# A change to a kernel

A Trainium2 kernel in raw Bass for eight cores. Each change is traced through the code before it is run; then its result is given, and at the end why.

## The inputs

From the reference program:

~~~python
kernel_name = 'mk_conv_preact_d2_conv_nchw256_b1e158'
_drawn_inputs = setup_inputs
def setup_inputs(seed: int = 0):
    np.random.seed(seed)
    _w = jnp.asarray
    def _rec_inputs():
        import jax
        import jax.numpy as jnp
        _gk = jax.random.key(seed)
        x = -0.000125 + 0.9999 * jax.random.normal(jax.random.fold_in(_gk, 1), (8, 256, 128, 128), jnp.float32)
        return x
    x = _rec_inputs()
    def _L0_conv_setup():
        import jax, jax.numpy as jnp
        import numpy as np
        HEADS = 4
        DIM_HEAD = 32
        EPS = 1e-05
        key = jax.random.key(seed)
        ks = jax.random.split(key, 4)
        B, dim, H, W = (8, 256, 128, 128)
        hidden = HEADS * DIM_HEAD
        x = jax.random.normal(ks[0], (B, dim, H, W), dtype=jnp.float32)
        qkv_w = jax.random.normal(ks[1], (3 * hidden, dim), dtype=jnp.float32) * (1.0 / np.sqrt(dim))
        conv_w = jax.random.normal(ks[2], (dim, hidden), dtype=jnp.float32) * (1.0 / np.sqrt(hidden))
        conv_b = jax.random.normal(ks[3], (dim,), dtype=jnp.float32) * 0.01
        gamma = jnp.ones((dim,), dtype=jnp.float32)
        beta = jnp.zeros((dim,), dtype=jnp.float32)
        return {'x': x, 'qkv_w': qkv_w, 'conv_w': conv_w, 'conv_b': conv_b, 'gamma': gamma, 'beta': beta}
    _L0_conv_all = _L0_conv_setup()
    _L0_conv_in = {k: v for k, v in _L0_conv_all.items() if k in ('qkv_w', 'conv_w', 'conv_b', 'gamma', 'beta', )}
    del _L0_conv_all
    def _L1_conv_setup():
        import jax, jax.numpy as jnp
        import numpy as np
        key = jax.random.key(seed)
        k1, k2, k3, k4 = jax.random.split(key, 4)
        B, C, O, H, W = (32, 256, 256, 56, 56)
        HID = max(C // 16, 8)
        x = jax.random.normal(k1, (B, C, H, W), dtype=jnp.float32)
        w_conv = jax.random.normal(k2, (O, C, 1, 1), dtype=jnp.float32) / np.sqrt(C)
        w_se1 = jax.random.normal(k3, (HID, C), dtype=jnp.float32) / np.sqrt(C)
        w_se_out = jax.random.normal(k4, (O * C, HID), dtype=jnp.float32) / np.sqrt(HID)
        return {'x': x, 'w_conv': w_conv, 'w_se1': w_se1, 'w_se_out': w_se_out}
    _L1_conv_all = _L1_conv_setup()
    _L1_conv_in = {k: v for k, v in _L1_conv_all.items() if k in ('w_conv', 'w_se1', 'w_se_out', )}
    del _L1_conv_all
    return {
        "x": x,
        "L0_conv_qkv_w": _L0_conv_in["qkv_w"],
        "L0_conv_conv_w": _L0_conv_in["conv_w"],
        "L0_conv_conv_b": _L0_conv_in["conv_b"],
        "L0_conv_gamma": _L0_conv_in["gamma"],
        "L0_conv_beta": _L0_conv_in["beta"],
        "L1_conv_w_conv": _L1_conv_in["w_conv"],
        "L1_conv_w_se1": _L1_conv_in["w_se1"],
        "L1_conv_w_se_out": _L1_conv_in["w_se_out"],
    }
def setup_inputs(seed=0):
    import zlib
    import numpy as np
    out = dict(_drawn_inputs(seed))
    spreads = {'L0_conv_gamma': (1.0, 0.6), 'L0_conv_beta': (0.0, 0.1)}
    factors = {'L0_conv_qkv_w': 8.0, 'L0_conv_conv_w': 8.0, 'L0_conv_conv_b': 8.0}
    for name, (base, spread) in spreads.items():
        noise = np.random.default_rng([zlib.crc32(name.encode()), seed]).standard_normal(out[name].shape)
        drawn = base * np.exp(spread * noise) if base else spread * noise
        out[name] = jnp.asarray(drawn.astype(out[name].dtype))
    for name, factor in factors.items():
        out[name] = (out[name] * factor).astype(out[name].dtype)
    return out
~~~

## The kernel

This version passes the check below. Parts that the changes do not touch are left out, as marked.

~~~python
import concourse.bass as bass
from concourse import mybir
from contextlib import ExitStack
F32 = mybir.dt.float32
F32R = mybir.dt.float32r
BF16 = mybir.dt.bfloat16
ALU = mybir.AluOpType
ACT = mybir.ActivationFunctionType
AXX = mybir.AxisListType.X
P = 128
HEADS, DH = 4, 32
HID = HEADS * DH
GC = 8
T = 512
NT = T // P
EPS = 1e-5
BIG = 3.0e38
PARTS = ((0, 0), (0, 1), (1, 0))
def block_program(nc, x, x_tok, qkv_t, conv_t, vecs_in, w1_t, se1_t, se_w, out):
    NCH = x.shape[0]
    NH = x.shape[2]
    N = NCH * T
    C = NH * P
    J = se1_t.shape[2]
    S1C = C + 2
    JS = P // J
    PAIRS = NCH // 2
    pieces = [(c, 2) for c in range(0, NCH - 8, 2)] + [(c, 1) for c in range(NCH - 8, NCH - 1)]
    q_dram = nc.dram_tensor("q_dram", (NCH, P, T), F32, kind="Internal").ap()
    se_dram = nc.dram_tensor("se_dram", (P, J // 2, C), F32, kind="Internal").ap()
    ctx = ExitStack()
    with ctx:
        def sb(name, shape, dtype=F32):
            return ctx.enter_context(nc.sbuf_tensor(name, shape, dtype))
        def sem(name):
            return ctx.enter_context(nc.semaphore(name))
        x_sb = sb("x_sb", [P, NCH, NH, T])
# ... lines 38 to 40 left out
        group = sb("group", [P, P])
        headmask = sb("headmask", [P, P])
        powers = sb("powers", [P, NH])
        wide = sb("wide", [P, NH * 3 * HID + NH * P])
        wT = wide[:, 0:NH * 3 * HID].rearrange("p (h o) -> p h o", h=NH)
        sT = wide[:, NH * 3 * HID:].rearrange("p (h c) -> p h c", h=NH)
        WB = wT[:, :, 0:C]
        wqk = sb("wqk", [P, 2, NH, 2 * HID], F32R)
        MThl = wqk[:, :, :, :].rearrange("p s h o -> p (s h o)")[:, 0:2 * C].rearrange("p (s c) -> p s c", s=2)
        convT = sb("convT", [P, C])
# ... lines 51 to 53 left out
        work = sb("work", [P, 8 * T])
# ... lines 55 to 61 left out
        WS = e_hl[:, :, :, :].rearrange("p t s c -> p (t s c)").rearrange("p (s h o) -> p s h o", s=2, h=NH)
# ... lines 63 to 77 left out
        MT = sb("MT", [P, C])
# ... lines 79 to 84 left out
        MOST = NCH - 10
        SIDE = [MOST + 2 * n for n in range(3)]
        side_mean, side_sq, side_dev, side_dd, side_d = (ctxm[:, n * len(SIDE):(n + 1) * len(SIDE)] for n in range(5))
        side_shift = ctxm[:, 32:34]
        MORE = MOST / (NCH - MOST)
        sm = sb("sm", [P, 22, NH])
        (DEV, SVAR, RR, NB, DELTA, D2, VB, RS, A, TT, CC, SQS, AD, MEAN1, VAR1, DEV1, S1, R1,
         VEC, DD, NM, MR) = (sm[:, n, :] for n in range(22))
        DEVS, D2S, VS = (sm[:, n:n + 2, :] for n in (0, 4, 6))
        pz = bn[:, :, :, :].rearrange("p h c s -> p (h c s)")[:, 0:C]
        spread = pz[:, :].rearrange("p (h c) -> p h c", h=NH)
        bn_rest = bn[:, :, :, :].rearrange("p h c s -> p (h c s)")[:, C:]
        qs = bn_rest[:, 0:NCH]
        qinv = bn_rest[:, NCH:NCH + 2 * NT * HEADS].rearrange("p (u a) -> p u a", u=2)
        DV, NADSQ, ADSQ, DEVSQ, MEANX = NM, SVAR, D2, DEV, VAR1
        hid = convT[:, 0:4]
        sq_cols = [convT[:, 4 + NH * n:4 + NH * (n + 1)] for n in range(PAIRS)]
        se1R = gram[:, :].rearrange("p (h m) -> p h m", h=NH)
        weights = sT[:, 1, :]
        xt_flat = xt_hl[:, :, :].rearrange("p t c -> p (t c)")
        pair_slots = [xhl[:, 0, :, :, :],
                      xt_flat[:, 0:4 * T].rearrange("p (c s n) -> p c s n", c=2, s=2),
                      qhl[:, :, :].rearrange("p c (s n) -> p c s n", s=2)]
        q_pairs = [pair_slots[n % 3] for n in range(PAIRS)]
        raw_slots = [work[:, 2 * w * T:2 * (w + 1) * T].rearrange("p (c n) -> p c n", c=2) for w in (3, 0, 1)]
        raw_slots = [xt[:, 0, :].rearrange("p (c n) -> p c n", c=2), raw_slots[0],
                     xt[:, 1, :].rearrange("p (c n) -> p c n", c=2)] + raw_slots[1:]
        raw_slot = [n % 5 for n in range(PAIRS)]
        raw_use = [raw_slot[:n + 1].count(raw_slot[n]) for n in range(PAIRS)]
        q_raw = [raw_slots[raw_slot[n]] for n in range(PAIRS)]
        scratch = work[:, 4 * T:6 * T].bitcast(BF16).rearrange("p (c n) -> p c n", c=4)
        scratch_last = [wide[:, h * T:(h + 1) * T].bitcast(BF16).rearrange("p (c n) -> p c n", c=2) for h in range(NH)]
        se_0 = work[:, :].rearrange("p (j o) -> p j o", j=J)
        se_1 = [xhl[:, 1, :, :, :].rearrange("p s h n -> p (s h n)").bitcast(F32).rearrange("p (j o) -> p j o", j=J // 2),
                xt[:, :, :].rearrange("p u c -> p (u c)").rearrange("p (j o) -> p j o", j=J // 2)]
        def se_sb(h, j):
            return se_0[:, j, :] if h == 0 else se_1[j // (J // 2)][:, j % (J // 2), :]
        x1_first = xt_flat[:, 0:4 * T].rearrange("p (s h n) -> p s h n", s=2, h=NH)
        PS = ctx.enter_context(nc.psum_tensor("PS", [P, 8, T], F32))
        ps_k = [PS[:, 0, :], PS[:, 7, :]]
        ps_qc, ps_qt, ps_eT, ps_qT = PS[:, 1, :], PS[:, 2, :], PS[:, 3, :], PS[:, 4, :]
        ps_S, ps_gram = PS[:, 5, 0:S1C], PS[:, 6, 0:2 * HID]
        mix_ring = [PS[:, 2 * n:2 * n + 2, :] for n in range(4)]
        ring = [PS[:, n, :] for n in (4, 5, 6, 7)]
        ps_sT, ps_ctx = [PS[:, 3, 0:P], PS[:, 2, 0:P]], PS[:, 3, C:C + P]
        ps_mt, ps_gm = PS[:, 5, 0:C], PS[:, 3, 0:C]
        ps_wb = [PS[:, 2, 0:C], PS[:, 3, 0:C]]
        ps_gmean1, ps_dev1, ps_hid, ps_const = PS[:, 0, 0:NH], PS[:, 0, 8:8 + NH], PS[:, 0, 16:17], PS[:, 0, 24:24 + NH]
        ps_gvar1 = PS[:, 1, 0:NH]
        ps_gmean, ps_gvar = (PS[:, 4, n:n + NH] for n in (0, 8))
        ps_ymean, ps_yvar = PS[:, 4, 64:64 + NH], PS[:, 6, 2 * HID:2 * HID + NH]
        ps_ctxm = PS[:, 7, 0:P]
        ps_qbias, ps_vbias = PS[:, 4, 0:1], PS[:, 0, P:2 * P]
        x_in = [sem(f"x_in{n}") for n in range(len(pieces))]
        x_last = [sem(f"x_last{h}") for h in range(NH)]
        wqk_in, wc_in, w1_in, se1_in, vec_in = (sem(n) for n in ("wqk_in", "wc_in", "w1_in", "se1_in", "vec_in"))
        se_bounced, se_in = sem("se_bounced"), [sem(f"se_in{h}") for h in range(NH)]
        pool_step, consts = sem("pool_step"), sem("consts")
        shift_seen, shift_ready, side_sums, side_ready = (sem(n) for n in ("shift_seen", "shift_ready", "side_sums", "side_ready"))
        xmost_ready, xstat_ready, xmean_ps, xvar_ready, xgvar_ps = (sem(n) for n in ("xmost_ready", "xstat_ready", "xmean_ps", "xvar_ready", "xgvar_ps"))
# ... lines 145 to 155 left out
        q_st = [sem(f"q_st{u}") for u in range(2)]
        sT_ps, sT_act, sT_dve, ctx_ps, ctxm_ready, mt_ps = (
            sem(n) for n in ("sT_ps", "sT_act", "sT_dve", "ctx_ps", "ctxm_ready", "mt_ps"))
        mth_ready, mtl_ready, mt_ready = (sem(n) for n in ("mth_ready", "mtl_ready", "mt_ready"))
        gram_ready, mu_ready, gm_ps, ymean_ps, pz_ready, yvar_ps, yvar_ready, a_ready = (
            sem(n) for n in ("gram_ready", "mu_ready", "gm_ps", "ymean_ps", "pz_ready", "yvar_ps", "yvar_ready", "a_ready"))
        q_in = [sem(f"q_in{n}") for n in range(5)]
        mixh_act, mixh_pool, mixl_ready = (sem(n) for n in ("mixh_act", "mixh_pool", "mixl_ready"))
        ring_full, ring_used, sq_done = sem("ring_full"), sem("ring_used"), sem("sq_done")
        mean1_ready, gmean1_ps, var1_ready, gvar1_ps, gvar1_ready, dev1_ready, vec1_ready = (
            sem(n) for n in ("mean1_ready", "gmean1_ps", "var1_ready", "gvar1_ps", "gvar1_ready", "dev1_ready", "vec1_ready"))
        se1r_ready, hidden_ps, hidden_exp, weights_ready = (sem(n) for n in ("se1r_ready", "hidden_ps", "hidden_exp", "weights_ready"))
        wb_ps, wb_ready, wsh_ready, ws_ready, const_ps = (
            sem(n) for n in ("wb_ps", "wb_ready", "wsh_ready", "ws_ready", "const_ps"))
        x1f_ready, x1h_ready, x1l_pool, x1l_dve, x1_used = (sem(n) for n in ("x1f_ready", "x1h_ready", "x1l_pool", "x1l_dve", "x1_used"))
        stored = sem("stored")
        SE_PIECES = 4
        SE_IN = [16 * 4, 16 * 3]
        MIXED = NH * PAIRS
        LOWS = PAIRS + 1
        WIDE = 5
        SQUARES = PAIRS - WIDE
        block = ctx.enter_context(nc.Block())
        def mix_high_ready(engine, n):
            engine.wait_ge(q_in[raw_slot[n]], 16 * raw_use[n])
            if n >= 3:
                engine.wait_ge(ring_full, NH * (n - 2))
            elif n == 0:
                engine.wait_ge(qc_ps, NCH - 1)
            elif n == 1:
                engine.wait_ge(S_ps, NCH)
            else:
                engine.wait_ge(gram_ps, NCH)
        @block.sync
        def _(sp):
            for n, (c, size) in enumerate(pieces):
                sp.dma_start(x_sb[:, c:c + size, :, :].rearrange("p c h n -> p c (h n)"),
                             x[c:c + size].rearrange("c p h n -> p c (h n)")).then_inc(x_in[n], 16)
                if n == 1:
                    sp.dma_start(wT[:, :, :], qkv_t).then_inc(wqk_in, 16)
            for h in range(NH):
                sp.dma_start(x_sb[:, NCH - 1, h, :], x[NCH - 1, :, h, :]).then_inc(x_last[h], 16)
            def load_tokens(g):
                u = g % 2
                if g >= 2:
                    sp.wait_ge(xtl_ready, g - 1)
                sp.dma_start(xt_v[:, u, :, :], x_tok[g]).then_inc(xt_in[u], 16)
            def spill(g):
                sp.wait_ge(qT_sb, g + 1)
                sp.dma_start(q_dram[g], qT[:, g % 2, :]).then_inc(q_st[g % 2], 16)
            def load_queries(n):
                if n >= 5:
                    sp.wait_ge(mixl_ready, n - 4 + LOWS - PAIRS)
                sp.dma_start(q_raw[n], q_dram[2 * n:2 * n + 2].rearrange("c p n -> p c n"))\
                  .then_inc(q_in[raw_slot[n]], 16)
            def load_se(h, k):
                js = slice(k * (J // SE_PIECES), (k + 1) * (J // SE_PIECES))
                dst = se_0 if h == 0 else xt[:, :, :].rearrange("p u c -> p (u c)").rearrange("p (j o) -> p j o", j=J // 2)
                off = 0 if h == 0 else J // 2
                sp.dma_start(dst[:, js.start - off:js.stop - off, :], se_w[h][:, js, :]).then_inc(se_in[h], 16)
            for h in range(NH):
                sp.wait_ge(x_last[h], 16)
            for g in range(2):
                load_tokens(g)
            sp.dma_start(convT[:, :], conv_t).then_inc(wc_in, 16)
            sp.dma_start(vecs[:, :, :], vecs_in).then_inc(vec_in, 16)
            sp.dma_start(w1T[:, :, :], w1_t).then_inc(w1_in, 16)
# ... lines 223 to 229 left out
            for u in range(2):
                sp.wait_ge(q_st[u], 16 * (NCH // 2 - 2))
            sp.wait_ge(xtl_ready, NCH - 1)
            load_queries(0)
# ... lines 234 to 243 left out
            spill(NCH - 1)
            for u in range(2):
                sp.wait_ge(q_st[u], 16 * (NCH // 2))
            sp.wait_ge(se_bounced, 16)
            sp.wait_ge(qc_ps, NCH)
            for n in range(5, PAIRS):
                load_queries(n)
                if n == 8:
                    sp.dma_start(se_1[0], se_dram).then_inc(se_in[1], 16)
            for low_of, h, k in ((11, 0, 3), (12, 1, 3), (13, 0, 0), (14, 0, 1), (15, 1, 2)):
                sp.wait_ge(mixl_ready, low_of + 1 + LOWS - PAIRS)
                load_se(h, k)
            sp.wait_ge(sq_done, NH * WIDE)
            load_se(0, 2)
            for n in range(NCH):
                if n < NCH - 1:
                    sp.wait_ge(ring_used, MIXED + NH * (n + 1))
                    sp.dma_start(out[n], x_sb[:, n, :, :]).then_inc(stored, 16)
                else:
                    for h in range(NH):
                        sp.wait_ge(ring_used, MIXED + NH * n + h + 1)
                        sp.dma_start(out[n, :, h, :], x_sb[:, n, h, :]).then_inc(stored, 16)
            sp.wait_ge(stored, 16 * (NCH - 1 + NH))
        @block.gpsimd
        def _(pool):
            gp = nc.gpsimd
            steps = [0]
            def step(ins):
                steps[0] += 1
                ins.then_inc(pool_step, 1)
                pool.wait_ge(pool_step, steps[0])
            step(gp.memset(ident[:, :], 0.0))
# ... lines 276 to 295 left out
            pool.sem_inc(shift_ready, 1)
            pool.wait_ge(side_sums, len(SIDE))
            step(gp.tensor_tensor(side_dev, side_mean, bn[:, 1, 0, 1:2].to_broadcast([P, len(SIDE)]), ALU.subtract))
            step(gp.tensor_tensor(side_dd, side_dev, side_dev, ALU.mult))
# ... lines 300 to 306 left out
            def low_tokens(g):
                pool.wait_ge(xth_ready, g + 1)
                gp.tensor_tensor(xt_hl[:, :, S1C:S1C + C], xt_v[:, g % 2, :, :], xt_hl[:, :, 0:C].bitcast(F32),
                                 ALU.subtract).then_inc(xtl_ready, 1)
            low_tokens(0)
            for g in range(NCH):
# ... lines 313 to 320 left out
                gp.tensor_tensor(qhl_tok[:, u, :, 1, :], q_tok[:, u, :, :], qhl_tok[:, u, :, 0, :].bitcast(F32),
                                 ALU.subtract).then_inc(ql_ready, 1)
            def mix_high(n):
                mix_high_ready(pool, n)
                gp.tensor_copy(q_pairs[n][:, :, 0, :], q_raw[n]).then_inc(mixh_pool, 1)
# ... lines 326 to 353 left out
            step(gp.tensor_tensor(CC, CC, vecs[:, 2, :], ALU.add))
            gp.tensor_tensor(MEAN1, CC, MEANX, ALU.add).then_inc(mean1_ready, 1)
            pool.wait_ge(se1_in, 16)
            gp.tensor_copy(se1R[:, :, :].rearrange("p h (j i) -> p (h j) i", i=JS),
                           se1T[:, :, :].rearrange("p h j -> p (h j)")[:, :, None].to_broadcast([P, NH * J, JS])).then_inc(se1r_ready, 1)
            pool.wait_ge(ring_full, NH * (PAIRS - 2))
            step(gp.tensor_copy(x1_first[:, 0, :, :], x_sb[:, 0, :, :]))
            gp.tensor_tensor(x1_first[:, 1, :, :], x_sb[:, 0, :, :], x1_first[:, 0, :, :].bitcast(F32),
                             ALU.subtract).then_inc(x1f_ready, 1)
            pool.wait_ge(gvar1_ready, 1)
            step(gp.tensor_tensor(R1, S1, powers[:, :], ALU.pow))
            gp.tensor_tensor(DV, DEV1, R1, ALU.mult).then_inc(dev1_ready, 1)
            pool.wait_ge(weights_ready, 1)
            def low(n, h):
                pool.wait_ge(x1h_ready, NH * (n - 1) + h + 1)
                b = (n + 1) % 2
                gp.tensor_tensor(xhl[:, b, 1, h, :], x_sb[:, n, h, :], xhl[:, b, 0, h, :].bitcast(F32),
                                 ALU.subtract).then_inc(x1l_pool, 1)
# ... lines 372 to 376 left out
        def _(act):
# ... lines 378 to 382 left out
            def high(g):
                if g >= 2:
                    act.wait_ge(qc_ps, g - 1)
                sc.activation(xhl[:, g % 2, 0, :, :], x_sb[:, g, :, :], ACT.Copy).then_inc(xh_ready, 1)
            act.wait_ge(x_in[0], 16)
            for g in range(2):
                high(g)
            act.wait_ge(shift_ready, 1)
            for n, c in enumerate(SIDE):
                for k in range(2):
                    if c + k < NCH - 8:
                        act.wait_ge(x_in[(c + k) // 2], 16)
                    else:
                        act.wait_ge(x_in[(NCH - 8) // 2 + c + k - (NCH - 8)], 16)
                sc.activation(side_out[:, 2 * n, :, :], x_sb[:, c:c + 2, 1, :], ACT.Copy, scale=1.0 / (2 * T),
                              accum_out=side_mean[:, n:n + 1])
# ... lines 399 to 401 left out
            for w in (1, 0):
                cols = slice(w * HID, (w + 1) * HID)
                for h in range(NH):
                    sc.activation(wqk[:, 0, h, cols], wT[:, h, cols], ACT.Copy, scale=RR[:, h:h + 1]).then_inc(wh_ready, 1)
            def exp_k(g):
                u = g % 2
                act.wait_ge(negmax_ready, g + 1)
                if g >= 2:
                    act.wait_ge(eT_ps, g - 1)
                sc.activation(e_k[:, u, :], ps_k[u], ACT.Exp, bias=shifts[:, (g + 1) % 3, 0:1]).then_inc(ek_ready, 1)
            def rescale(g):
                u = g % 2
                if g >= 2:
                    act.wait_ge(acc_done, g - 1)
                sc.activation(alpha[:, u:u + 1], shifts[:, g % 3, 0:1], ACT.Exp, scale=-1.0,
                              bias=shifts[:, (g + 1) % 3, 0:1]).then_inc(alpha_ready, 1)
            def copy_eT(g):
                act.wait_ge(eT_ps, g + 1)
                if g >= 1:
                    act.wait_ge(S_ps, g)
                sc.activation(e_hl[:, :, 0, :], ps_eT.rearrange("p (t c) -> p t c", t=NT), ACT.Copy).then_inc(eh_ready, 1)
            def high_tokens(g):
                act.wait_ge(xt_in[g % 2], 16 * (g // 2 + 1))
                if g >= 1:
                    act.wait_ge(S_ps, g)
                sc.activation(xt_hl[:, :, 0:C], xt_v[:, g % 2, :, :], ACT.Copy).then_inc(xth_ready, 1)
            def copy_qc(g):
                act.wait_ge(qc_ps, g + 1)
                if g >= 2:
                    act.wait_ge(qt_ps, g - 1)
                sc.activation(qc[:, g % 2, :], ps_qc, ACT.Identity, bias=qbias[:, 0:1]).then_inc(qc_sb, 1)
            def exp_q(g):
                act.wait_ge(q_shift, g + 1)
                sc.activation(q_sb[:, g % 2, :, :], q_sb[:, g % 2, :, :], ACT.Exp).then_inc(q_exp, 1)
            def high_q(g):
                act.wait_ge(qn_ready, g + 1)
                if g >= 2:
                    act.wait_ge(gram_ps, g - 1)
                sc.activation(qhl_tok[:, g % 2, :, 0, :], q_tok[:, g % 2, :, :], ACT.Copy).then_inc(qh_ready, 1)
            def copy_qT(g):
                act.wait_ge(qT_ps, g + 1)
                if g >= 2:
                    act.wait_ge(q_st[g % 2], 16 * (g // 2))
                sc.activation(qT[:, g % 2, :], ps_qT, ACT.Copy, accum_out=qs[:, g:g + 1]).then_inc(qT_sb, 1)
            high_tokens(0)
            act.wait_ge(qbias_ps, 1)
            sc.activation(qbias[:, :], ps_qbias, ACT.Copy).then_inc(qbias_ready, 1)
            for g in range(NCH + 1):
                if g >= 1:
# ... lines 451 to 467 left out
            act.wait_ge(vbias_ps, 1)
            sc.activation(vbias[:, :], ps_vbias, ACT.Copy).then_inc(vbias_ready, 1)
            def mix_high(n):
                mix_high_ready(act, n)
                sc.activation(q_pairs[n][:, :, 0, :], q_raw[n], ACT.Copy).then_inc(mixh_act, 1)
            mix_high(0)
            high_q(NCH - 1)
            act.wait_ge(sT_ps, 1)
            sc.activation(sT[:, 0, :], ps_sT[0], ACT.Copy, scale=RR[:, 0:1]).then_inc(sT_act, 1)
            copy_qT(NCH - 1)
            mix_high(1)
            act.wait_ge(mt_ps, 1)
            sc.activation(MT[:, :], ps_mt, ACT.Copy).then_inc(mt_ready, 1)
            sc.activation(MThl[:, 0, :], ps_mt, ACT.Copy).then_inc(mth_ready, 1)
            def squares(n, h):
                pairs = (2 * n, 2) if n < WIDE else (WIDE + n, 1)
                act.wait_ge(ring_used, NH * (sum(pairs) - 1) + h + 1)
                earlier = NH * n + h - (n > WIDE)
                if earlier >= 1:
                    act.wait_ge(sq_done, earlier)
                sc.activation(scratch if pairs[1] == 2 else scratch_last[h], x_sb[:, 2 * pairs[0]:2 * sum(pairs), h, :], ACT.Square,
                              scale=float(N) ** -0.5, bias=NB[:, h:h + 1], accum_out=sq_cols[n][:, h:h + 1]).then_inc(sq_done, 1)
            mix_high(2)
            mix_high(4)
            for u in range(2):
                act.wait_ge(q_st[u], 16 * (NCH // 2))
            for n in range(SQUARES):
                squares(n, 0)
                if 2 * n + 6 < PAIRS:
                    mix_high(2 * n + 6)
                squares(n, 1)
            def high_mixed(n):
                for h in range(NH):
                    if n == 1:
                        act.wait_ge(ring_full, MIXED)
                    elif n == 2:
                        act.wait_ge(wb_ps, NH)
                    elif h == 0:
                        act.wait_ge(x1_used, n - 2)
                    else:
                        act.wait_ge(ring_full, MIXED + NH * (n - 1))
                    sc.activation(xhl[:, (n + 1) % 2, 0, h, :], x_sb[:, n, h, :], ACT.Copy).then_inc(x1h_ready, 1)
            high_mixed(1)
            act.wait_ge(hidden_ps, 1)
            sc.activation(hid[:, 0:1], ps_hid, ACT.Exp, scale=-1.0).then_inc(hidden_exp, 1)
            for h in range(NH):
                act.wait_ge(wb_ps, h + 1)
                sc.activation(WS[:, 0, h, :], ps_wb[h], ACT.Copy, scale=R1[:, h:h + 1]).then_inc(wsh_ready, 1)
            for n in range(2, NCH):
                high_mixed(n)
        @block.tensor
        def _(pe):
            mm = nc.tensor.matmul
            transpose = nc.tensor.transpose
            pe.wait_ge(consts, 1)
            def warm(n, dst=ps_k[0]):
                for _ in range(n):
                    mm(dst[:, 0:P], ident[:, :], ident[:, :], start=True, stop=True)
            pe.wait_ge(xmost_ready, 1)
            mm(ps_gmean, group[:, :], CC, start=True, stop=False)
            pe.wait_ge(x_in[-1], 16)
            warm(10)
            pe.wait_ge(xstat_ready, 1)
            mm(ps_gmean, group[:, :], mv[:, 1, :, 0], start=False, stop=True).then_inc(xmean_ps, 1)
            warm(3)
            pe.wait_ge(xvar_ready, 1)
            for n in range(2):
                ins = mm(ps_gvar, group[:, :], VS[:, n, :], start=(n == 0), stop=(n == 1))
            ins.then_inc(xgvar_ps, 1)
            def project(dst, g, w):
                n = 0
                for h in range(NH):
                    if g == 0:
                        pe.wait_ge(wh_ready, NH * (1 - w) + h + 1)
                    for a, b in PARTS:
                        if g == 0 and a == 1:
                            pe.wait_ge(wl_ready, NH * (1 - w) + h + 1)
                        last = mm(dst, wqk[:, a, h, w * HID:(w + 1) * HID], xhl[:, g % 2, b, h, :],
                                  start=(n == 0), stop=(n == len(PARTS) * NH - 1))
                        n += 1
                return last
            def product_k(g):
                pe.wait_ge(xl_ready, g + 1)
                if g >= 2:
                    pe.wait_ge(ek_ready, g - 1)
                project(ps_k[g % 2], g, 1).then_inc(k_ps, 1)
            def product_q(g):
                if g >= 1:
                    pe.wait_ge(qc_sb, g)
                project(ps_qc, g, 0).then_inc(qc_ps, 1)
            def tokens_of(dst, src):
                for t in range(NT):
                    last = transpose(dst[:, t * P:(t + 1) * P], src[:, t * P:(t + 1) * P], ident[:, :])
                return last
            def transpose_k(g):
                pe.wait_ge(ek_ready, g + 1)
                if g >= 1:
                    pe.wait_ge(el_ready, g)
                tokens_of(ps_eT, e_k[:, g % 2, :]).then_inc(eT_ps, 1)
            def transpose_q(g):
                pe.wait_ge(qc_sb, g + 1)
                if g >= 1:
                    pe.wait_ge(q_shift, g)
                tokens_of(ps_qt, qc[:, g % 2, :]).then_inc(qt_ps, 1)
            def transpose_back(g):
                pe.wait_ge(qn_ready, g + 1)
                if g >= 1:
                    pe.wait_ge(qT_sb, g)
                for t in range(NT):
                    last = transpose(ps_qT[:, t * P:(t + 1) * P], q_tok[:, g % 2, t, :], ident[:, :])
                last.then_inc(qT_ps, 1)
            def product_S(g):
                pe.wait_ge(el_ready, g + 1)
                pe.wait_ge(xtl_ready, g + 1)
                if g >= 1:
                    pe.wait_ge(acc_done, g)
                for t in range(NT):
                    high, low = xt_hl[:, t, 0:S1C], xt_hl[:, t, S1C:S1C + C]
                    mm(ps_S, e_hl[:, t, 0, :], high, start=(t == 0), stop=False)
                    mm(ps_S[:, 0:C], e_hl[:, t, 0, :], low, start=False, stop=False)
                    last = mm(ps_S, e_hl[:, t, 1, :], high, start=False, stop=(t == NT - 1))
                last.then_inc(S_ps, 1)
            def gram_matrix(g):
                pe.wait_ge(ql_ready, g + 1)
                for t in range(NT):
                    last = mm(ps_gram, qhl_tok[:, g % 2, t, 0, :],
                              qhl_tok[:, g % 2, t, :, :].rearrange("p s c -> p (s c)"),
                              start=(g == 0 and t == 0), stop=(g == NCH - 1 and t == NT - 1))
                last.then_inc(gram_ps, 1)
            warm(6)
            for g in range(NCH):
# ... lines 599 to 642 left out
            pe.wait_ge(ctxm_ready, 1)
            mm(ps_mt, ctxm[:, :], convT[:, :], start=True, stop=True).then_inc(mt_ps, 1)
            def mixed(n):
                pe.wait_ge(mixl_ready, n + 1 if n == 0 else n + 1 + LOWS - PAIRS)
                for h in range(NH):
                    if n >= 2:
                        pe.wait_ge(ring_used, NH * (n - 2) + h + 1)
                    for c in range(2):
                        for m, (a, b) in enumerate(PARTS):
                            last = mm(mix_ring[n % 2 * NH + h][:, c, :], MThl[:, a, h * P:(h + 1) * P],
                                      q_pairs[n][:, c, b, :], start=(m == 0), stop=(m == len(PARTS) - 1))
                    last.then_inc(ring_full, 1)
            pe.wait_ge(qc_sb, NCH)
            pe.wait_ge(q_shift, NCH)
            warm(2)
            pe.wait_ge(mt_ready, 1)
            pe.wait_ge(gram_ready, 1)
            mm(ps_gm, gram_q[:, :], MT[:, :], start=True, stop=True).then_inc(gm_ps, 1)
            pe.wait_ge(mu_ready, 1)
            for h in range(NH):
# ... lines 663 to 668 left out
            for n in range(PAIRS):
# ... lines 670 to 673 left out
                mixed(n)
            pe.wait_ge(mean1_ready, 1)
            pe.wait_ge(ring_used, MIXED - 3)
            mm(ps_gmean1, group[:, :], MEAN1, start=True, stop=True).then_inc(gmean1_ps, 1)
            mm(ps_gvar1, group[:, :], NADSQ, start=True, stop=False)
            pe.wait_ge(w1_in, 16)
            pe.wait_ge(ring_used, MIXED - 2)
            for h in range(NH):
                mm(ps_wb[h], ident[:, :], w1T[:, h, :], start=True, stop=False)
            for n in range(SQUARES):
                if n == SQUARES - 1:
                    pe.wait_ge(vec1_ready, 1)
                    mm(ps_gvar1, group[:, :], DEVSQ, start=False, stop=False)
                    pe.wait_ge(ring_used, MIXED)
                    warm(2, ring[3])
                pe.wait_ge(sq_done, NH * (n + 1))
                ins = mm(ps_gvar1, group[:, :], sq_cols[n], start=False, stop=(n == SQUARES - 1))
            ins.then_inc(gvar1_ps, 1)
            warm(2, ring[3])
            pe.wait_ge(se1r_ready, 1)
            pe.wait_ge(dev1_ready, 1)
            for h in range(NH):
                ins = mm(ps_hid, se1R[:, h, :], DV[:, h:h + 1], start=(h == 0), stop=(h == NH - 1))
            ins.then_inc(hidden_ps, 1)
            warm(1, ring[3])
            pe.wait_ge(weights_ready, 1)
            for h in range(NH):
                pe.wait_ge(se_in[h], SE_IN[h])
                for v in range(P // (4 * JS)):
                    for q in range(4):
                        ins = mm(ps_wb[h][32 * q:32 * (q + 1), :], weights[:, 32 * v:32 * (v + 1)],
                                 se_sb(h, 4 * q + v), start=False, stop=(v == 3))
                ins.then_inc(wb_ps, 1)
            for n in range(NCH):
                parts = x1_first if n == 0 else xhl[:, (n + 1) % 2, :, :, :]
                for o in range(NH):
                    pe.wait_ge(ring_used, MIXED + NH * (n - 2) + o + 1)
                order = [(h, o) for h in range(NH) for o in range(NH)]
                if n == NCH - 1:
                    order.sort(key=lambda ho: ho[1])
                for h, o in order:
                    if n == 0:
                        pe.wait_ge(ws_ready, h + 1)
                        pe.wait_ge(x1f_ready, 1)
                    elif h == 0 or n == 1:
                        pe.wait_ge(x1l_pool, n + (n > 1) + h)
                    else:
                        pe.wait_ge(x1l_dve, n - 1)
                    for m, (a, b) in enumerate(PARTS):
                        last = mm(ring[n % 2 * NH + o], WS[:, a, h, o * P:(o + 1) * P], parts[:, b, h, :],
                                  start=(h == 0 and m == 0), stop=(h == NH - 1 and m == len(PARTS) - 1))
                    if h == NH - 1:
                        last.then_inc(ring_full, 1)
                    elif o == NH - 1 and n > 0:
                        last.then_inc(x1_used, 1)
                if n == 0:
                    pe.wait_ge(wb_ready, NH)
                    for o in range(NH):
                        for h in range(NH):
# ... lines 733 to 736 left out
        def _(dve):
            v_ = nc.vector
            def low(g):
                dve.wait_ge(xh_ready, g + 1)
                v_.tensor_tensor(xhl[:, g % 2, 1, :, :], x_sb[:, g, :, :], xhl[:, g % 2, 0, :, :].bitcast(F32),
                                 ALU.subtract).then_inc(xl_ready, 1)
# ... lines 743 to 750 left out
            for n, (c0, size) in enumerate(pieces):
                dve.wait_ge(x_in[n], 16)
                for c in range(c0, c0 + size):
                    for h in range(NH):
# ... lines 755 to 780 left out
            v_.scalar_tensor_tensor(VS[:, 0, :], D2S[:, 0, :], MORE, TT, ALU.mult, ALU.add)
            v_.tensor_tensor(VS[:, 1, :], D2S[:, 1, :], mv[:, 1, :, 1], ALU.add).then_inc(xvar_ready, 1)
            v_.tensor_tensor(meanx[:, :], CC, mv[:, 1, :, 0], ALU.add)
            dve.drain()
            v_.tensor_scalar(NB, meanx[:, :], -(float(N) ** -0.5) / (MORE + 1.0), None, ALU.mult)
            v_.tensor_scalar(meanx[:, :], meanx[:, :], 1.0 / (MORE + 1.0), None, ALU.mult)
            dve.wait_ge(xgvar_ps, 1)
            v_.tensor_scalar(S1, ps_gvar, 1.0 / (MORE + 1.0), EPS, ALU.mult, ALU.add).then_inc(xgvar_ready, 1)
            for w in (1, 0):
                cols = slice(w * HID, (w + 1) * HID)
                for h in range(NH):
                    dve.wait_ge(wh_ready, NH * (1 - w) + h + 1)
                    v_.scalar_tensor_tensor(wqk[:, 1, h, cols], wT[:, h, cols], RR[:, h:h + 1],
                                            wqk[:, 0, h, cols].bitcast(F32), ALU.mult, ALU.subtract).then_inc(wl_ready, 1)
            dve.wait_ge(xdev_ready, 1)
            v_.tensor_tensor(MR, NM, RR, ALU.mult).then_inc(mr_ready, 1)
# ... lines 797 to 800 left out
            def maximum_k(g):
                u = g % 2
                dve.wait_ge(k_ps, g + 1)
                v_.tensor_reduce(shifts[:, g % 3, 1:2], ps_k[u], axis=AXX, op=ALU.max, negate=True)
                dve.drain()
                if g >= 2:
                    dve.wait_ge(alpha_ready, g - 1)
                v_.tensor_reduce(shifts[:, (g + 1) % 3, 0:1], shifts[:, g % 3, :], axis=AXX, op=ALU.min)\
                  .then_inc(negmax_ready, 1)
            def shift_q(g):
                u = g % 2
                dve.wait_ge(qt_ps, g + 1)
                q4 = ps_qt.rearrange("p (t e d) -> p t e d", t=NT, d=DH)
                qm4 = qm[:, :].rearrange("p (t e) -> p t e", e=HEADS)
                v_.tensor_reduce(qm4, q4, axis=AXX, op=ALU.max)
                dve.drain()
                if g >= 2:
                    dve.wait_ge(qT_ps, g - 1)
                    dve.wait_ge(ql_ready, g - 1)
                v_.tensor_tensor(q_sb[:, u, :, :].rearrange("p (t e) d -> p t e d", e=HEADS), q4,
                                 qm4[:, :, :, None].to_broadcast([P, NT, HEADS, DH]), ALU.subtract).then_inc(q_shift, 1)
            def sums_q(g):
                u = g % 2
                dve.wait_ge(q_exp, g + 1)
                v_.tensor_reduce(qsum[:, :], q_sb[:, u, :, :], axis=AXX, op=ALU.add)
                dve.drain()
                if g >= 2:
                    dve.wait_ge(qn_ready, g - 1)
                v_.reciprocal(qinv[:, u, :], qsum[:, :]).then_inc(q_inv, 1)
            def accumulate(g):
                u = g % 2
                dve.wait_ge(S_ps, g + 1)
                dve.wait_ge(alpha_ready, g + 1)
                v_.scalar_tensor_tensor(acc[:, :], acc[:, :], alpha[:, u:u + 1], ps_S, ALU.mult, ALU.add)\
                  .then_inc(acc_done, 1)
            def low_e(g):
                dve.wait_ge(eh_ready, g + 1)
                v_.tensor_tensor(e_hl[:, :, 1, :], ps_eT.rearrange("p (t c) -> p t c", t=NT),
                                 e_hl[:, :, 0, :].bitcast(F32), ALU.subtract).then_inc(el_ready, 1)
# ... lines 840 to 890 left out
            def add_mixed(n):
                for h in range(NH):
                    dve.wait_ge(ring_full, NH * n + h + 1)
                    v_.scalar_tensor_tensor(x_sb[:, 2 * n:2 * n + 2, h, :], mix_ring[n % 2 * NH + h], A[:, h:h + 1],
                                            x_sb[:, 2 * n:2 * n + 2, h, :], ALU.mult, ALU.add).then_inc(ring_used, 1)
            dve.wait_ge(a_ready, 1)
            for n in range(PAIRS):
                add_mixed(n)
            dve.wait_ge(gmean1_ps, 1)
            v_.tensor_tensor(DEV1, MEAN1, ps_gmean1, ALU.subtract)
            v_.tensor_tensor(ps_dev1, MEAN1, ps_gmean1, ALU.subtract)
            v_.tensor_tensor(VEC, CC, ps_gmean1, ALU.subtract)
            dve.drain()
            v_.tensor_tensor(DEVSQ, ps_dev1, DEV1, ALU.mult).then_inc(vec1_ready, 1)
            dve.wait_ge(gvar1_ps, 1)
            v_.tensor_scalar(S1, ps_gvar1, EPS, None, ALU.add).then_inc(gvar1_ready, 1)
            dve.wait_ge(dev1_ready, 1)
            v_.tensor_tensor(VEC, VEC, R1, ALU.mult)
            dve.wait_ge(hidden_exp, 1)
            v_.tensor_scalar(hid[:, 1:2], hid[:, 0:1], 1.0, None, ALU.add)
            v_.tensor_copy(hid[:, 2:3], ps_hid)
            dve.drain()
            v_.reciprocal(hid[:, 3:4], hid[:, 1:2])
            dve.drain()
            v_.tensor_scalar(weights, spots[:, :], hid[:, 2:3], hid[:, 3:4], ALU.mult, ALU.mult).then_inc(weights_ready, 1)
            for h in range(NH):
                dve.wait_ge(wsh_ready, h + 1)
                v_.scalar_tensor_tensor(WS[:, 1, h, :], ps_wb[h], R1[:, h:h + 1],
                                        WS[:, 0, h, :].bitcast(F32), ALU.mult, ALU.subtract).then_inc(ws_ready, 1)
            for h in range(NH):
                v_.tensor_copy(WB[:, h, :], ps_wb[h]).then_inc(wb_ready, 1)
            for n in range(NCH):
                if 2 <= n + 1 < NCH:
                    dve.wait_ge(x1h_ready, NH * (n + 1))
                    v_.tensor_tensor(xhl[:, n % 2, 1, 1, :], x_sb[:, n + 1, 1, :],
                                     xhl[:, n % 2, 0, 1, :].bitcast(F32), ALU.subtract).then_inc(x1l_dve, 1)
                if n == 0:
                    dve.wait_ge(const_ps, 1)
                    v_.tensor_tensor(DD, CC, ps_const, ALU.add)
                    dve.drain()
                for o in range(NH):
                    dve.wait_ge(ring_full, MIXED + NH * n + o + 1)
                    v_.scalar_tensor_tensor(x_sb[:, n, o, :], ring[n % 2 * NH + o], DD[:, o:o + 1], x_sb[:, n, o, :],
                                            ALU.add, ALU.add).then_inc(ring_used, 1)
def kernel(x, L0_conv_qkv_w, L0_conv_conv_w, L0_conv_conv_b, L0_conv_gamma, L0_conv_beta,
           L1_conv_w_conv, L1_conv_w_se1, L1_conv_w_se_out):
    import numpy as np
    import concourse.bacc as bacc
    from concourse.bass_utils import run_bass_kernel_spmd
    x = np.asarray(x)
    B, C, H, W = x.shape
    N, NH = H * W, C // P
    NCH = N // T
    by_half = lambda w: np.ascontiguousarray(np.asarray(w).reshape(NH, P, -1).transpose(1, 0, 2))
    vectors = np.stack([np.asarray(v).reshape(NH, P) for v in (L0_conv_conv_b, L0_conv_gamma, L0_conv_beta)])
    w_conv = np.asarray(L1_conv_w_conv)[:, :, 0, 0]
    J = np.asarray(L1_conv_w_se1).shape[0]
    weights = {
        "qkv_t": by_half(np.asarray(L0_conv_qkv_w).T),
        "conv_t": np.ascontiguousarray(np.asarray(L0_conv_conv_w).T),
        "vecs_in": np.ascontiguousarray(vectors.transpose(2, 0, 1)),
        "w1_t": by_half(w_conv.T),
        "se1_t": by_half(np.asarray(L1_conv_w_se1).T),
        "se_w": np.ascontiguousarray(np.asarray(L1_conv_w_se_out).reshape(-1, NH, J, P // J, J).transpose(1, 4, 3, 2, 0))
                .reshape(NH, P, J, -1),
    }
    maps = []
    for b in range(B):
        image = x[b].reshape(NH, P, NCH, T)
        tokens = x[b].reshape(C, NCH, NT, P)
        maps.append({"x": np.ascontiguousarray(image.transpose(2, 1, 0, 3)),
                     "x_tok": np.ascontiguousarray(tokens.transpose(1, 3, 2, 0)), **weights})
    nc = bacc.Bacc("TRN2", target_bir_lowering=False, num_devices=B)
    ins = [nc.dram_tensor(name, a.shape, mybir.dt.from_np(a.dtype), kind="ExternalInput").ap()
           for name, a in maps[0].items()]
    out = nc.dram_tensor("x2", maps[0]["x"].shape, F32, kind="ExternalOutput").ap()
    block_program(nc, *ins, out)
    r = run_bass_kernel_spmd(nc, maps, core_ids=list(range(B)))
    images = [r.results[b]["x2"].transpose(2, 1, 0, 3).reshape(C, H, W) for b in range(B)]
    return np.stack(images)
~~~

## The check

Each version is built for the chip and then run in the instruction-level simulator with its race detector on. The run must end, and the outputs must be finite and agree with the reference within bounds. A version can fail by a data race, a semaphore race, a deadlock, NaN or inf, wrong values, a read of memory that it has not written, or a refusal by the build. The simulator fills memory that was never written with NaN and refuses most reads of bytes that still belong to an earlier tile. The race detector takes semaphore waits and drains, with what follows from them, as order. Queue order serves between TensorE's matmuls and transposes, except in the row-tile case below; on another engine it does not order a compute instruction's write after an earlier compute instruction's read, whatever the distance. It also counts as data races, when nothing orders them, two engines on one PSUM bank and 32-partition quadrant, reads included; two matmuls from different row tiles of one tiling mode into one bank and quadrant; and two Pool instructions in which different Q7 cores both read or both write the same 16 partitions, the cores being counted from each operand's start partition. A wait on an engine's compute instruction covers its earlier compute instructions. Most reads of SBUF or PSUM bytes last written under another tensor's name are refused, padding included.

## Change 1, to the kernel above

~~~diff
--- before.py
+++ after.py
@@ -98,6 +98,7 @@
         qinv = bn_rest[:, NCH:NCH + 2 * NT * HEADS].rearrange("p (u a) -> p u a", u=2)
         DV, NADSQ, ADSQ, DEVSQ, MEANX = NM, SVAR, D2, DEV, VAR1
         hid = convT[:, 0:4]
+        sq_all = convT[:, 4:4 + NH * PAIRS].rearrange("p (n h) -> p h n", h=NH)
         sq_cols = [convT[:, 4 + NH * n:4 + NH * (n + 1)] for n in range(PAIRS)]
         se1R = gram[:, :].rearrange("p (h m) -> p h m", h=NH)
         weights = sT[:, 1, :]
@@ -112,8 +113,7 @@
         raw_slot = [n % 5 for n in range(PAIRS)]
         raw_use = [raw_slot[:n + 1].count(raw_slot[n]) for n in range(PAIRS)]
         q_raw = [raw_slots[raw_slot[n]] for n in range(PAIRS)]
-        scratch = work[:, 4 * T:6 * T].bitcast(BF16).rearrange("p (c n) -> p c n", c=4)
-        scratch_last = [wide[:, h * T:(h + 1) * T].bitcast(BF16).rearrange("p (c n) -> p c n", c=2) for h in range(NH)]
+        scratch = [wide[:, h * T:(h + 1) * T].bitcast(BF16).rearrange("p (c n) -> p c n", c=2) for h in range(NH)]
         se_0 = work[:, :].rearrange("p (j o) -> p j o", j=J)
         se_1 = [xhl[:, 1, :, :, :].rearrange("p s h n -> p (s h n)").bitcast(F32).rearrange("p (j o) -> p j o", j=J // 2),
                 xt[:, :, :].rearrange("p u c -> p (u c)").rearrange("p (j o) -> p j o", j=J // 2)]
@@ -162,8 +162,8 @@
         q_in = [sem(f"q_in{n}") for n in range(5)]
         mixh_act, mixh_pool, mixl_ready = (sem(n) for n in ("mixh_act", "mixh_pool", "mixl_ready"))
         ring_full, ring_used, sq_done = sem("ring_full"), sem("ring_used"), sem("sq_done")
-        mean1_ready, gmean1_ps, var1_ready, gvar1_ps, gvar1_ready, dev1_ready, vec1_ready = (
-            sem(n) for n in ("mean1_ready", "gmean1_ps", "var1_ready", "gvar1_ps", "gvar1_ready", "dev1_ready", "vec1_ready"))
+        mean1_ready, gmean1_ps, var1_ready, gvar1_ps, gvar1_ready, dev1_ready, vec1_ready, sqs_ready = (
+            sem(n) for n in ("mean1_ready", "gmean1_ps", "var1_ready", "gvar1_ps", "gvar1_ready", "dev1_ready", "vec1_ready", "sqs_ready"))
         se1r_ready, hidden_ps, hidden_exp, weights_ready = (sem(n) for n in ("se1r_ready", "hidden_ps", "hidden_exp", "weights_ready"))
         wb_ps, wb_ready, wsh_ready, ws_ready, const_ps = (
             sem(n) for n in ("wb_ps", "wb_ready", "wsh_ready", "ws_ready", "const_ps"))
@@ -172,9 +172,8 @@
         SE_PIECES = 4
         SE_IN = [16 * 4, 16 * 3]
         MIXED = NH * PAIRS
+        LAST = ((0, slice(0, T)), (1, slice(0, T // 2)), (1, slice(T // 2, T)))
         LOWS = PAIRS + 1
-        WIDE = 5
-        SQUARES = PAIRS - WIDE
         block = ctx.enter_context(nc.Block())
         def mix_high_ready(engine, n):
             engine.wait_ge(q_in[raw_slot[n]], 16 * raw_use[n])
@@ -250,20 +249,18 @@
                 load_queries(n)
                 if n == 8:
                     sp.dma_start(se_1[0], se_dram).then_inc(se_in[1], 16)
-            for low_of, h, k in ((11, 0, 3), (12, 1, 3), (13, 0, 0), (14, 0, 1), (15, 1, 2)):
+            for low_of, h, k in ((11, 0, 3), (12, 1, 3), (12, 0, 2), (13, 0, 0), (14, 0, 1), (15, 1, 2)):
                 sp.wait_ge(mixl_ready, low_of + 1 + LOWS - PAIRS)
                 load_se(h, k)
-            sp.wait_ge(sq_done, NH * WIDE)
-            load_se(0, 2)
             for n in range(NCH):
                 if n < NCH - 1:
                     sp.wait_ge(ring_used, MIXED + NH * (n + 1))
                     sp.dma_start(out[n], x_sb[:, n, :, :]).then_inc(stored, 16)
                 else:
-                    for h in range(NH):
-                        sp.wait_ge(ring_used, MIXED + NH * n + h + 1)
-                        sp.dma_start(out[n, :, h, :], x_sb[:, n, h, :]).then_inc(stored, 16)
-            sp.wait_ge(stored, 16 * (NCH - 1 + NH))
+                    for k, (h, cols) in enumerate(LAST):
+                        sp.wait_ge(ring_used, MIXED + NH * n + k + 1)
+                        sp.dma_start(out[n, :, h, cols], x_sb[:, n, h, cols]).then_inc(stored, 16)
+            sp.wait_ge(stored, 16 * (NCH - 1 + len(LAST)))
         @block.gpsimd
         def _(pool):
             gp = nc.gpsimd
@@ -480,21 +477,16 @@
             sc.activation(MT[:, :], ps_mt, ACT.Copy).then_inc(mt_ready, 1)
             sc.activation(MThl[:, 0, :], ps_mt, ACT.Copy).then_inc(mth_ready, 1)
             def squares(n, h):
-                pairs = (2 * n, 2) if n < WIDE else (WIDE + n, 1)
-                act.wait_ge(ring_used, NH * (sum(pairs) - 1) + h + 1)
-                earlier = NH * n + h - (n > WIDE)
-                if earlier >= 1:
-                    act.wait_ge(sq_done, earlier)
-                sc.activation(scratch if pairs[1] == 2 else scratch_last[h], x_sb[:, 2 * pairs[0]:2 * sum(pairs), h, :], ACT.Square,
+                act.wait_ge(ring_used, NH * n + h + 1)
+                if n >= 1:
+                    act.wait_ge(sq_done, NH * (n - 1) + h + 1)
+                sc.activation(scratch[h], x_sb[:, 2 * n:2 * n + 2, h, :], ACT.Square,
                               scale=float(N) ** -0.5, bias=NB[:, h:h + 1], accum_out=sq_cols[n][:, h:h + 1]).then_inc(sq_done, 1)
             mix_high(2)
-            mix_high(4)
-            for u in range(2):
-                act.wait_ge(q_st[u], 16 * (NCH // 2))
-            for n in range(SQUARES):
+            for n in range(PAIRS):
                 squares(n, 0)
-                if 2 * n + 6 < PAIRS:
-                    mix_high(2 * n + 6)
+                if n % 2 == 0 and n + 4 < PAIRS:
+                    mix_high(n + 4)
                 squares(n, 1)
             def high_mixed(n):
                 for h in range(NH):
@@ -525,8 +517,8 @@
                     mm(dst[:, 0:P], ident[:, :], ident[:, :], start=True, stop=True)
             pe.wait_ge(xmost_ready, 1)
             mm(ps_gmean, group[:, :], CC, start=True, stop=False)
-            pe.wait_ge(x_in[-1], 16)
-            warm(10)
+            pe.wait_ge(x_in[-3], 16)
+            warm(9)
             pe.wait_ge(xstat_ready, 1)
             mm(ps_gmean, group[:, :], mv[:, 1, :, 0], start=False, stop=True).then_inc(xmean_ps, 1)
             warm(3)
@@ -680,22 +672,22 @@
             pe.wait_ge(ring_used, MIXED - 2)
             for h in range(NH):
                 mm(ps_wb[h], ident[:, :], w1T[:, h, :], start=True, stop=False)
-            for n in range(SQUARES):
-                if n == SQUARES - 1:
-                    pe.wait_ge(vec1_ready, 1)
-                    mm(ps_gvar1, group[:, :], DEVSQ, start=False, stop=False)
-                    pe.wait_ge(ring_used, MIXED)
-                    warm(2, ring[3])
+            pe.wait_ge(vec1_ready, 1)
+            mm(ps_gvar1, group[:, :], DEVSQ, start=False, stop=False)
+            warm(3, ring[3])
+            pe.wait_ge(sqs_ready, 1)
+            mm(ps_gvar1, group[:, :], SQS, start=False, stop=False)
+            for n in range(PAIRS - 2, PAIRS):
                 pe.wait_ge(sq_done, NH * (n + 1))
-                ins = mm(ps_gvar1, group[:, :], sq_cols[n], start=False, stop=(n == SQUARES - 1))
+                ins = mm(ps_gvar1, group[:, :], sq_cols[n], start=False, stop=(n == PAIRS - 1))
             ins.then_inc(gvar1_ps, 1)
-            warm(2, ring[3])
+            warm(5, ring[3])
             pe.wait_ge(se1r_ready, 1)
             pe.wait_ge(dev1_ready, 1)
             for h in range(NH):
                 ins = mm(ps_hid, se1R[:, h, :], DV[:, h:h + 1], start=(h == 0), stop=(h == NH - 1))
             ins.then_inc(hidden_ps, 1)
-            warm(1, ring[3])
+            warm(4, ring[3])
             pe.wait_ge(weights_ready, 1)
             for h in range(NH):
                 pe.wait_ge(se_in[h], SE_IN[h])
@@ -708,10 +700,10 @@
                 parts = x1_first if n == 0 else xhl[:, (n + 1) % 2, :, :, :]
                 for o in range(NH):
                     pe.wait_ge(ring_used, MIXED + NH * (n - 2) + o + 1)
-                order = [(h, o) for h in range(NH) for o in range(NH)]
+                order = [(h, o, slice(0, T)) for h in range(NH) for o in range(NH)]
                 if n == NCH - 1:
-                    order.sort(key=lambda ho: ho[1])
-                for h, o in order:
+                    order = [(h, o, cols) for o, cols in LAST for h in range(NH)]
+                for h, o, cols in order:
                     if n == 0:
                         pe.wait_ge(ws_ready, h + 1)
                         pe.wait_ge(x1f_ready, 1)
@@ -720,7 +712,7 @@
                     else:
                         pe.wait_ge(x1l_dve, n - 1)
                     for m, (a, b) in enumerate(PARTS):
-                        last = mm(ring[n % 2 * NH + o], WS[:, a, h, o * P:(o + 1) * P], parts[:, b, h, :],
+                        last = mm(ring[n % 2 * NH + o][:, cols], WS[:, a, h, o * P:(o + 1) * P], parts[:, b, h, cols],
                                   start=(h == 0 and m == 0), stop=(h == NH - 1 and m == len(PARTS) - 1))
                     if h == NH - 1:
                         last.then_inc(ring_full, 1)
@@ -902,6 +894,8 @@
             v_.tensor_tensor(VEC, CC, ps_gmean1, ALU.subtract)
             dve.drain()
             v_.tensor_tensor(DEVSQ, ps_dev1, DEV1, ALU.mult).then_inc(vec1_ready, 1)
+            dve.wait_ge(sq_done, NH * (PAIRS - 2))
+            v_.tensor_reduce(SQS, sq_all[:, :, 0:PAIRS - 2], axis=AXX, op=ALU.add).then_inc(sqs_ready, 1)
             dve.wait_ge(gvar1_ps, 1)
             v_.tensor_scalar(S1, ps_gvar1, EPS, None, ALU.add).then_inc(gvar1_ready, 1)
             dve.wait_ge(dev1_ready, 1)
@@ -928,9 +922,9 @@
                     dve.wait_ge(const_ps, 1)
                     v_.tensor_tensor(DD, CC, ps_const, ALU.add)
                     dve.drain()
-                for o in range(NH):
-                    dve.wait_ge(ring_full, MIXED + NH * n + o + 1)
-                    v_.scalar_tensor_tensor(x_sb[:, n, o, :], ring[n % 2 * NH + o], DD[:, o:o + 1], x_sb[:, n, o, :],
+                for k, (o, cols) in enumerate(LAST if n == NCH - 1 else [(o, slice(0, T)) for o in range(NH)]):
+                    dve.wait_ge(ring_full, MIXED + NH * n + k + 1)
+                    v_.scalar_tensor_tensor(x_sb[:, n, o, cols], ring[n % 2 * NH + o][:, cols], DD[:, o:o + 1], x_sb[:, n, o, cols],
                                             ALU.add, ALU.add).then_inc(ring_used, 1)
 def kernel(x, L0_conv_qkv_w, L0_conv_conv_w, L0_conv_conv_b, L0_conv_gamma, L0_conv_beta,
            L1_conv_w_conv, L1_conv_w_se1, L1_conv_w_se_out):
~~~

### Trace

1. The diff in order, with NCH = 32, NH = 2, PAIRS = 16, MIXED = 32, T = 512, J = 16.
 - `sq_all`: a new view of convT columns 4:36, laid out p h n.
 - `scratch`: two bf16 views of `wide`, for all squares; the work view goes.
 - New semaphore `sqs_ready`.
 - `LAST`: three pieces, (0, 0:512), (1, 0:256), (1, 256:512). WIDE and SQUARES go.
 - SP: `load_se(0, 2)` moves behind the low_of 12 wait; the final stores follow LAST.
 - ACT: squares per pair, a new mix_high order, the two q_st waits removed.
 - PE: an earlier x_in wait and warm(9); the SQS matmul; `wait_ge(ring_used, MIXED)` removed; more warms; the last chunk split by columns into ring banks 6 and 7.
 - DVE: a reduce into SQS; the last chunk in three pieces.

2. Does the scratch in `wide` overwrite live data? `scratch[0]` is wide 0:512 and `scratch[1]` is wide 512:1024, which takes in the wT tail and all of sT. The first write is now squares(0, h), after `act.wait_ge(ring_used, NH * n + h + 1)`, that is 1 and 2. add_mixed(0) follows mixed(0), and PE issues that after the printed ps_mt product; ctxm is already consumed there. The sT and wT operands belong to that earlier chain, and a wait on an engine's compute instruction covers its earlier compute instructions. Later, `weights` is written after hidden_exp and WB after wsh_ready, both from ACT instructions behind all squares. Those writes are ordered.

3. Is the reuse of one scratch ordered? squares(1,0) waits sq_done >= 1, the increment of squares(0,0); squares(8,1) waits 16, that of squares(7,1); squares(15,1) waits 30, that of squares(14,1). Every rewrite of the scratch has its own wait. accum_out goes to distinct columns 4:36 of convT, whose last printed reader is the ps_mt product, before ring_full.

4. Do the removed q_st waits and the mix_high order leave a gap or a cycle? The q_st waits guarded the scratch in work 4T:6T, which ACT no longer writes. mix_high on ACT now runs 0, 1, 2, then n + 4 for even n: n = 0 gives 4, n = 6 gives 10, n = 10 gives 14, n = 12 gives none. That is the earlier set on ACT. squares(0,0) needs ring_used 1, which mix_high(0) feeds. mix_high(4) needs ring_full 4, from mixed(0) and mixed(1). squares(10,0) needs mixed(10), whose high copy came at n = 6; mix_high(14) then needs ring_full 24, through mixed(11). mix_low is partly left out. The printed waits close no cycle.

5. Is `load_se(0, 2)` early? It fills work 4T:6T, with raw slots at 6T:8T, 0:2T and 2T:4T. SP has already waited `q_st[u], 16 * (NCH // 2)` for both u, and now mixl_ready >= 14. No query slot lies in that quarter, and the scratch has left it. se_in[0] still receives four pieces, 64; se_in[1] receives the bounced load and two pieces, 48. SE_IN agrees.

6. SQS: `v_.tensor_reduce(SQS, sq_all[:, :, 0:PAIRS - 2], ...)` reads [P, 2, 14] and writes [P, 2] in fp32 SBUF, legal on VectorE. It waits sq_done >= 28, the increment of squares(13,1). PE waits sqs_ready, adds SQS, then waits sq_done 30 and 32 for columns 14 and 15. All sixteen pairs are counted once. The squares wait only on add_mixed results, which DVE finished earlier, so the new DVE wait cannot lock. Earlier uses of the SQS slot are in no printed line.

7. `pe.wait_ge(ring_used, MIXED)` is gone while `warm(3, ring[3])` writes bank 7. Can DVE still be reading mix_ring[3], banks 6 and 7? PE has waited vec1_ready, incremented by DVE's DEVSQ instruction after all of add_mixed. That wait covers the earlier DVE reads. ps_gvar1 sits in bank 1, so warms in bank 7 leave its accumulation bits alone. x_in[-3] only gates identity matmuls into bank 0, and xstat_ready still guards the statistics operand.

8. The last chunk, n = 31: `order = [(h, o, cols) for o, cols in LAST for h in range(NH)]` gives (0,0,all), (1,0,all), (0,1,0:256), (1,1,0:256), (0,1,256:512), (1,1,256:512). The ring index is 1*2 + o: o = 0 is ring[2], bank 6; both halves of o = 1 are ring[3], bank 7. The h = 1 steps increment ring_full to 32 + 62 + 1, 2 and 3 = 95, 96 and 97. DVE waits exactly 95, 96 and 97, and SP waits the same ring_used values. The counts match.
 x1_used gains one extra increment at the second half, but its last waiter wants 29.

9. Does the second half's `start` harm the first half's sum? The Trainium skill's PSUM page says a `first_mm` matmul clears bits over the whole bank and leaves data. The first half's group is finished by then, so its values stand.

10. May DVE read the first half while PE writes the second? DVE, at k = 1, passes `dve.wait_ge(ring_full, MIXED + NH * n + k + 1)` = 96 and reads `ring[3][:, 0:256]`. PE, after the increment to 96, goes straight to `mm(ring[n % 2 * NH + o][:, cols], ...)` with cols 256:512, in bank 7, all 128 partitions. Which PE wait stands between? The ring_used waits come at the head of the chunk: MIXED + NH*29 + 1 and + 2, values 91 and 92, about chunk 29. Inside the loop, h = 0 waits x1l_pool and h = 1 waits x1l_dve >= 30; the DVE subtraction giving 30 is issued during n = 30, before this read. None of them waits for ring_used 96. In the other direction DVE waits only 96, not 97. So a VectorE read and a TensorE write of bank 7, in every quadrant, have no order.

11. Do disjoint columns excuse it? The PSUM page says a different address in the same bank and quadrant still collides, and asks for a guard by bank × quadrant. The check counts such a pair as a data race. The earlier order gave each o its own bank with one group in it, and DVE read only after that group; the column split creates the overlap.

12. The rest of the tail: DVE writes x_sb pieces in disjoint columns, SP stores each after its own ring_used value, and the final wait is 16 * (31 + 3), matching 34 stores.

13. Weighing: the scratch move, the reduce and the semaphore counts close on printed lines. The split of chunk 31's second output block leaves PE writing bank 7 while DVE may read it, with no wait either way on any schedule. The forecast is a data race by PSUM bank conflict in the last chunk, met before any value comparison.

Verdict before the run: it fails with a data race (chance of passing: 4 in 100).

### Result

The version failed with a data race.

~~~text
PsumBankConflict: PSUM bank conflict (core 0): DVE READ(PS) and the earlier PE WRITE(PS) both use PSUM bank 7, partitions 0-31, and nothing orders them: the earlier instruction is PE instruction #1966 and engine DVE is only synchronized with PE instructions through #1960.
Prior Instruction I-4417 :  PE Matmult out=[dt.float32@PS_set+3840:[[4096, 128], [1, 256]]] in=[dt.float32r@xhl_set+768:[[4096, 128], [1, 256]], dt.float32r@e_hl_set+896:[[1024, 128], [1, 128]]] start_tensor_calc=False stop_tensor_calc=True tile_size=(128, 128) tile_position=(0, 0)  update:S[ring_full]++1
Current Instruction I-5581 : DVE TensorScalarPtr wait:S[ring_full]>=96 out=[dt.float32@x_sb_set+32256:[[32768, 128], [1, 256]]] in=[dt.float32@PS_set+3584:[[4096, 128], [1, 256]], dt.float32@sm_set+39:[[44, 128], [1, 1]], dt.float32@x_sb_set+32256:[[32768, 128], [1, 256]]] op0=AluOpType.add reverse0=False op1=AluOpType.add reverse1=False apply_transpose=False is_tensor_scalar_addr=False is_scalar_tensor_tensor=True is_tensor_tensor_scan=False negate_second_output=False  update:S[ring_used]++1
~~~

## Trying a fix

Step 10 found it: DVE's read at PS+3584, released by ring_full >= 96, is unordered against PE #1966's write at PS+3840; both use bank 7. The second half needs a free bank. Bank 2 qualifies without a new wait: PE already passed `wb_ready`.

~~~diff
--- before.py
+++ after.py
@@ -174,4 +174,6 @@
         MIXED = NH * PAIRS
         LAST = ((0, slice(0, T)), (1, slice(0, T // 2)), (1, slice(T // 2, T)))
+        def out_bank(n, o, cols):
+            return PS[:, 2, :] if cols.start else ring[n % 2 * NH + o]
         LOWS = PAIRS + 1
         block = ctx.enter_context(nc.Block())
@@ -713,5 +715,5 @@
                         pe.wait_ge(x1l_dve, n - 1)
                     for m, (a, b) in enumerate(PARTS):
-                        last = mm(ring[n % 2 * NH + o][:, cols], WS[:, a, h, o * P:(o + 1) * P], parts[:, b, h, cols],
+                        last = mm(out_bank(n, o, cols)[:, cols], WS[:, a, h, o * P:(o + 1) * P], parts[:, b, h, cols],
                                   start=(h == 0 and m == 0), stop=(h == NH - 1 and m == len(PARTS) - 1))
                     if h == NH - 1:
@@ -925,5 +927,5 @@
                 for k, (o, cols) in enumerate(LAST if n == NCH - 1 else [(o, slice(0, T)) for o in range(NH)]):
                     dve.wait_ge(ring_full, MIXED + NH * n + k + 1)
-                    v_.scalar_tensor_tensor(x_sb[:, n, o, cols], ring[n % 2 * NH + o][:, cols], DD[:, o:o + 1], x_sb[:, n, o, cols],
+                    v_.scalar_tensor_tensor(x_sb[:, n, o, cols], out_bank(n, o, cols)[:, cols], DD[:, o:o + 1], x_sb[:, n, o, cols],
                                             ALU.add, ALU.add).then_inc(ring_used, 1)
 def kernel(x, L0_conv_qkv_w, L0_conv_conv_w, L0_conv_conv_b, L0_conv_gamma, L0_conv_beta,
~~~

Only the third piece has a nonzero `cols.start`, so it alone moves to bank 2, for writer and reader alike. That bank's last printed readers are the `ps_wb[0]` copies, ordered before PE by `wsh_ready`, `ws_ready` and `wb_ready`. Its `start` clears old bits, and all counts stay 95, 96 and 97. The remaining risk is a fault behind left-out lines, such as an earlier reader of `wide` or `SQS`; that seems small. Chance of passing: 88 in 100.

The patched version passed the check.

The run confirms that the overlap in bank 7 is gone and that no other fault shows; the patched version was not run on a chip. The patch cures the fault, adds no wait, and keeps the column split and its overlap. "The second half needs a free bank" is too strong: a PE wait for ring_used 96 would also order the pair, giving up that overlap. Bank 3 is another place, likewise free after `wb_ready`. That no engine reads bank 2 after `wb_ready` until the third piece rests on printed lines: the rest of the ACT and DVE programs is printed in full, and the other engines cannot read PSUM.

## Why change 1 failed

Two engines on one PSUM bank and 32-partition quadrant need an order, whatever columns they touch; the stated check says so, and so does the Trainium skill's PSUM page. Before the change each output block of the last chunk was one group in a bank of its own, and DVE read it only after PE had finished with that bank.

A chip would be harmed if the accesses coincide: the PSUM page measured status 1004 and mostly wrong data in colliding reads.

The trace in hindsight. The forecast was right, by the real cause. Step 10 decided it, and step 11 rightly refused disjoint columns as an excuse.

Step 6 is false in "The squares wait only on add_mixed results": for n >= 1 they also wait sq_done, and `mix_high` on the same queue waits q_in and ring_full. Its conclusion stands on the patched version.

Step 2's claim about readers of sT and wT, and step 4's finding of no cycle, rest partly on left-out lines. Step 4 calls mix_low partly left out, but no printed line defines it or raises mixl_ready. The patched version keeps those edits and passed, which settles both doubts for the simulator.

To carry over. When one output block is split by columns so that VectorE can drain the first part while TensorE computes the second, check that the parts lie in different PSUM banks or that a wait separates them; disjoint columns of one bank and quadrant still collide.
